# A change to a kernel

A Trainium2 kernel in raw Bass. Each change is traced through the code before it is run; then its result is given, and at the end why.

## The inputs

From the reference program:

~~~python
kernel_name = 'mk_seq_preln_d4_jaxref_r8_d91d40'
~~~

The reference program's inputs, by name, type and shape:

~~~text
L0_attn_x: float32 [4, 512, 128]
L0_attn_w_qkv: float32 [384, 128]
L0_attn_w_o: float32 [128, 128]
L0_ffn_q_node_w: float32 [15, 128]
L0_ffn_q_node_b: float32 [15]
L0_ffn_q_w1: float32 [16, 128, 64]
L0_ffn_q_b1: float32 [16, 64]
L0_ffn_q_w2: float32 [16, 64, 128]
L0_ffn_q_b2: float32 [16, 128]
L0_ffn_k_node_w: float32 [15, 128]
L0_ffn_k_node_b: float32 [15]
L0_ffn_k_w1: float32 [16, 128, 64]
L0_ffn_k_b1: float32 [16, 64]
L0_ffn_k_w2: float32 [16, 64, 128]
L0_ffn_k_b2: float32 [16, 128]
L0_ffn_v_node_w: float32 [15, 128]
L0_ffn_v_node_b: float32 [15]
L0_ffn_v_w1: float32 [16, 128, 64]
L0_ffn_v_b1: float32 [16, 64]
L0_ffn_v_w2: float32 [16, 64, 128]
L0_ffn_v_b2: float32 [16, 128]
L1_attn_Wq: float32 [128, 128]
L1_attn_Wk: float32 [128, 128]
L1_attn_Wv: float32 [128, 128]
L1_attn_Wout: float32 [128, 128]
L1_attn_bout: float32 [128]
L1_ffn_router_w: float32 [128, 16]
L1_ffn_router_b: float32 [16]
L1_ffn_w_gate: float32 [16, 128, 176]
L1_ffn_w_up: float32 [16, 128, 176]
L1_ffn_w_down: float32 [16, 176, 128]
L1_ffn_sw_gate: float32 [128, 176]
L1_ffn_sw_up: float32 [128, 176]
L1_ffn_sw_down: float32 [176, 128]
L2_attn_in_proj_w: float32 [256, 128]
L2_attn_conv_w: float32 [128, 1, 4]
L2_attn_conv_b: float32 [128]
L2_attn_x_proj_w: float32 [33, 128]
L2_attn_dt_proj_w: float32 [128, 1]
L2_attn_dt_proj_b: float32 [128]
L2_attn_A_log: float32 [128, 16]
L2_attn_out_proj_w: float32 [128, 128]
L2_ffn_Wg: float32 [128, 8]
L2_ffn_W1: float32 [8, 128, 256]
L2_ffn_W2: float32 [8, 128, 256]
L2_ffn_W3: float32 [8, 256, 128]
L3_attn_W_in: float32 [128, 128]
L3_attn_b_in: float32 [128]
L3_attn_W_gx: float32 [128, 128]
L3_attn_b_gx: float32 [128]
L3_attn_W_ga: float32 [128, 128]
L3_attn_b_ga: float32 [128]
L3_attn_a_param: float32 [128]
L3_attn_W_out: float32 [128, 128]
L3_attn_b_out: float32 [128]
L3_ffn_weight: float32 [8, 128, 128]
L3_ffn_bias: float32 [8, 128]
L3_ffn_router_weight: float32 [8, 128]
L3_ffn_router_bias: float32 [8]
~~~

## The kernel

This version passes the check below. Parts that the changes do not touch are left out, as marked.

~~~python
from contextlib import ExitStack
import numpy as np
import concourse.bass as bass
from concourse import mybir
F32 = mybir.dt.float32
BF16 = mybir.dt.bfloat16
U32 = mybir.dt.uint32
ALU = mybir.AluOpType
ACT = mybir.ActivationFunctionType
AX = mybir.AxisListType
P = 128
D = 128
NB, S = 4, 512
TT = S // P
# ... lines 15 to 22 left out
HEADS, DH = 16, 8
SCALE1 = float(DH ** (-0.25))
GROUPS = HEADS // 4
PARTS = 3
MROW = PARTS * PARTS * DH
# ... lines 28 to 39 left out
def shape_constants():
    bf = mybir.dt.np(BF16)
    eye = np.eye(P, dtype=np.float32)
    center = (eye - np.float32(1.0 / D)).astype(np.float32)
# ... lines 44 to 67 left out
    for j in range(4):
        sumspread[32 * j + DH, 32 * j:32 * j + 32] = 1.0
    before = np.triu(np.ones((P, P), np.float32), 1)
    iota = np.broadcast_to(np.arange(16, dtype=np.float32), (P, 16)).copy()
    row_of = np.arange(K1 * NTOK, dtype=np.float32).reshape(K1, NT, P).transpose(2, 0, 1).copy()
    return {
        "c_eye": eye, "c_center": center, "c_mean": mean, "c_ones": ones, "c_leafpath": leafpath.astype(bf),
# ... lines 75 to 77 left out
def build(nc, a, out):
    with ExitStack() as ctx:
        held = {}
        ctx.enter_context(nc.allow_non_contiguous_dma(reason="a bias goes one element to a partition"))
        def sb(name, shape, dt=F32):
            return ctx.enter_context(nc.sbuf_tensor("sb_" + name, shape, dt))
        def sem(name):
            if name not in held:
                held[name] = ctx.enter_context(nc.semaphore(name))
            return held[name]
        psum = ctx.enter_context(nc.psum_tensor("psum", [P, 8, S], F32))
        x = sb("x", [P, NB, S])
        h = sb("h", [P, NB, S])
        eye, center, mean, ones = (sb(n, [P, P]) for n in ("eye", "center", "mean", "ones"))
        sumspread, before, iota = sb("sumspread", [P, P]), sb("before", [P, P], BF16), sb("iota", [P, 16])
        row_of = sb("row_of", [P, K1, NT])
        row_at = sb("row_at", [P, 2, PT], U32)
        ones_b = sb("ones_b", [P, P], BF16)
        eye_b = sb("eye_b", [P, P], BF16)
        leafpath = sb("leafpath", [P, P], BF16)
        offpath = sb("offpath", [P, HCH, P], BF16)
        pick = sb("pick", [KSTACK, 32, P], BF16)
        eps = sb("eps", [P, 1])
        one = sb("one", [P, 1])
        WV0, WO0, WQ1, WK1, WV1, WO1, WX2, WZ2, WOUT2, WSSM, WROUT3, WNODE = range(12)
        wT = sb("wT", [P, 12, D])
        nodeT = wT[:, WNODE, :]
        WIDE = sb("wide", [P, 6 * LEAVES * LEAF_W])
        w1 = [WIDE[:, f * 1024:(f + 1) * 1024] for f in range(3)]
        w2 = [WIDE[:, (3 + f) * 1024:(4 + f) * 1024].rearrange("p (c o) -> p c o", c=HCH) for f in range(3)]
        w1_2 = WIDE[:, 0:2048].rearrange("p (e n) -> p e n", e=E2)
        w2_2 = WIDE[:, 2048:4096].rearrange("p (e n) -> p e n", e=E2)
        w3_2 = WIDE[:, 4096:6144].rearrange("p (e k n) -> p e k n", e=E2, k=2)
        b1 = sb("b1", [P, 3, HCH])
# ... lines 112 to 117 stand in the diff
        HI = 64
        shared_hi = sb("shared_hi", [P, HI + F1R])
        shared_down = sb("shared_down", [P, 2, D])
        gate_up, down_ = sb("gate_up", [P, 2, 2, 2 * F1]), sb("down", [P, 2, 2, 2, D])
        v32 = sb("v32", [P, TT, HEADS, 32])
        qstack = sb("qstack", [P, HEADS, S], BF16)
        kstack = sb("kstack", [P, HEADS, S], BF16)
        wconv = sb("wconv", [P, DCONV, D])
        conv_diag = sb("conv_diag", [P, DCONV, P])
        ygate = sb("ygate", [P, S])
        conv_w, conv_b = sb("conv_w", [P, DCONV]), sb("conv_b", [P, 1])
        dt_w, dt_b = sb("dt_w", [P, 1]), sb("dt_b", [P, 1])
        a_neg = sb("a_neg", [P, NSTATE])
        dt_rep = sb("dt_rep", [P, P])
        wg2 = sb("wg2", [P, E2])
        W_IN, W_GX, W_GA, W_OUT = range(4)
        w_3 = sb("w_3", [P, 4, D])
        b_3 = sb("b_3", [P, 4])
# ... lines 136 to 142 left out
        SCR = 15360
        scr = sb("scr", [P, SCR])
        def view(at, n, dt=F32):
            return scr[:, at:at + n] if dt is F32 else scr[:, at:at + n].bitcast(dt)
        squares = view(0, 2 * S).rearrange("p (r s) -> p r s", r=2)
        rstd = view(2 * S, NB * S).rearrange("p (b s) -> p b s", b=NB)
        squares_one, centered_one, rstd_one = (view(12800 + S * n, S) for n in range(3))
        wraw = view(4096, 12 * D).rearrange("p (n d) -> p n d", n=12)
        rows = view(8192, NB * TT * D).rearrange("p (t d) -> p t d", d=D)
        part_r, part_b = view(14336, S)[0:2 * NSTATE], view(14848, S // 2, BF16)[0:2 * NSTATE]
        hidden = view(0, 6 * S).rearrange("p (g f s) -> p g f s", g=2, f=3)
        probsT0 = view(3072, TT * S).rearrange("p (k s) -> p k s", k=TT)
        qT0, kT0, v0 = view(5120, S), view(5632, S), view(6144, S)
        probs0 = view(14336, 2 * S).rearrange("p (r s) -> p r s", r=2)
        leaf = view(8832, S)
        gates = view(9344, S, BF16).rearrange("p (r s) -> p r s", r=2)
        token_sum, value_sum, attn0 = (sb(n, [P, NB]) for n in ("token_sum", "value_sum", "attn0"))
        expT = view(0, 4096).rearrange("p (r j s) -> p r j s", r=2, j=4)
# ... lines 161 to 167 stand in the diff
        max_rows = view(7808, S, BF16).rearrange("p (r s) -> p r s", r=2)
        head_raw = view(8320, S)
        head_outs = [view(at, S) for at in (4096, 4608, 5120, 5632, 6144, 8832, 14336, 14848)]
        def head_out(n):
            return head_outs[n % len(head_outs)]
        MAX_BANKS, HEADS_BANK, MISC_BANK = (0, 1, 4, 5), 7, 6
        inverse = view(9344, S)
        UP2, PROD2, HID2, SPREAD2, HID_LAG, DOWN_LAG = 3, 8, 3, 8, 6, 8
        gact2, hid2, turned2, prod2, spread2 = (view(at, n * S).rearrange("p (r s) -> p r s", r=n)
                                                for at, n in ((0, UP2), (1536, HID2), (3072, NB), (6656, PROD2), (10752, SPREAD2)))
        NC2, N2 = 2 * E2, NB * 2 * E2
        def by_expert(at):
            return view(at, NT * E1).rearrange("p (t e) -> p t e", t=NT)
        def by_choice(n, dt=F32):
            return view(5632 + n * K1 * NT, K1 * NT, dt).rearrange("p (k t) -> p k t", k=K1)
        first1, second1 = (by_expert(4352 + 256 * n) for n in range(2))
        top1 = view(5376, NT * 8).rearrange("p (t k) -> p t k", t=NT)
        top1_at = view(5504, NT * 8, U32).rearrange("p (t k) -> p t k", t=NT)
# ... lines 186 to 249 left out
        q_bounce = nc.dram_tensor("q_bounce", [HEADS, PARTS, DH, S], BF16, kind="Internal").ap()
        k_bounce = nc.dram_tensor("k_bounce", [HEADS, PARTS, DH, S], BF16, kind="Internal").ap()
# ... lines 252 to 286 left out
        def run_tiles(engine, steps):
            per = 2 * PT
            def turn_of(u, begin):
                for c in range(per):
                    for k, step in enumerate(steps):
# ... lines 292 to 295 left out
                        elif not begin:
# ... lines 297 to 300 left out
            last = E1 // 4 - 1
            for c in range(len(steps) - 1):
                for k, step in enumerate(steps):
                    if step is not None and k > c:
                        step(last, per + c - k, per * last + per + c - k, False)
        block = ctx.enter_context(nc.Block())
        @block.sync
        def _(sp):
            sp.dma_start(eye[:], a["c_eye"]).then_inc(sem("input_loaded"), 16)
# ... lines 310 to 314 left out
            square = {WV0: a["L0_attn_w_qkv"][2 * D:3 * D, :], WO0: a["L0_attn_w_o"], WQ1: a["L1_attn_Wq"], WK1: a["L1_attn_Wk"],
                      WV1: a["L1_attn_Wv"], WO1: a["L1_attn_Wout"], WX2: a["L2_attn_in_proj_w"][0:D, :],
# ... lines 317 to 375 left out
            for g in range(GROUPS):
                for j in range(4):
                    head = 4 * g + j
                    load("woT_ready", woT[32 * j:32 * j + DH, g, :], wT[head * DH:(head + 1) * DH, WO1, :])
# ... lines 380 to 385 left out
            def stack(b, g):
                hs = slice(4 * g, 4 * g + 4)
                for j in range(PARTS):
                    rows_j = slice(PARTS * DH * j, PARTS * DH * (j + 1))
                    sp.dma_start(qstack[rows_j, hs, :], q_bounce[hs].rearrange("h i d s -> (i d) h s")).then_inc(stacked[g], 16)
                    for i in range(PARTS):
                        r = DH * (PARTS * j + i)
                        sp.dma_start(kstack[r:r + DH, hs, :], k_bounce[hs, j].rearrange("h d s -> d h s")).then_inc(stacked[g], 16)
# ... lines 394 to 399 left out
            def stack_batch(b, first, last):
                for g in range(GROUPS):
                    n = GROUPS * b + g
                    if g == 0 or not last:
# ... lines 404 to 406 left out
                    if g < GROUPS - 1 or not last:
                        stack_maxima(*((b, g + 1) if g < GROUPS - 1 else (b + 1, 0)))
                    if g == 0 and not last:
# ... lines 410 to 478 left out
                        picks3_loaded[2 * b + k][0], 16)
            orr = out.rearrange("(t p) d -> p t d", p=P)
            for b in range(NB):
                sp.wait_ge(sem("out_rows"), b + 1)
                sp.dma_start(orr[:, b * TT:(b + 1) * TT, :], rows[:, b * TT:(b + 1) * TT, :]).then_inc(sem("stored"), 16)
            sp.wait_ge(sem("stored"), 16 * NB)
        @block.gpsimd
        def _(pool):
            clears = [(wraw, 0.0), (b2[:], 0.0), (node_b[:], 0.0), (eps[:], EPS), (one[:], 1.0), (woT[:], 0.0),
                      (blank, 0.0), (shared_down[:], 0.0), (down_[:], 0.0), (v32[:], 0.0), (qstack[64:P, :, :], 0.0), (kstack[64:96, :, :], 0.0),
                      (kstack[96:P, :, :], 1.0), (wparts[:], 0.0), (ones_b[:], 1.0), (bias3[:], 0.0), (router1_row[:], 0.0),
                      (router3_row[:], 0.0), (shared_hi[:], 0.0)]
            assert len(clears) == N_CLEARED - 1
            for n, (t, value) in enumerate(clears):
                if n >= 1:
                    pool.wait_ge(sem("cleared"), n)
                pool.memset(t, value).then_inc(sem("cleared"), 1)
            pool.wait_ge(sem("cleared"), N_CLEARED - 1)
# ... lines 497 to 502 stand in the diff
            for p, part in enumerate(PARTS1):
                for b in part:
                    ts = slice(b * TT, (b + 1) * TT)
                    pool.wait_ge(sem("h_rows_ready"), b + 1)
                    nc.gpsimd.tensor_copy(h_rows[1][:, ts, 0:D], h_rows[0][:, ts, 0:D]).then_inc(sem("rows_doubled"), 1)
                    if b < NB - 1:
                        nc.gpsimd.tensor_tensor(x[:, b, :], x[:, b, :], h[:, b, :], ALU.add).then_inc(sem("h_added"), 1)
                pool.wait_ge(sem("rows_doubled"), part[-1] + 1)
                pool.wait_ge(setup, SETUP.index(f"places1_{p}") + 1)
                for t in range(NT)[tiles_of(part)]:
                    for k in range(K1):
                        nc.gpsimd.indirect_dma_start(
                            out=expert_in, out_offset=bass.IndirectOffsetOnAxis(ap=scatter_at[:, k, t:t + 1], axis=0),
                            in_=h_rows[k][:, t, :], in_offset=None, bounds_check=E1 * CAP - 1,
                            oob_is_err=False).then_inc(sem("scattered"), 16)
            nc.gpsimd.tensor_tensor(x[:, NB - 1, :], x[:, NB - 1, :], h[:, NB - 1, :], ALU.add).then_inc(sem("h_added"), 1)
            for q in range(NPAIR):
                pool.wait_ge(sem("rows_known"), q + 1)
# ... lines 521 to 542 left out
        def _(pe):
            def bank(n, m=S):
                return psum[:, n, 0:m]
            def mm(out_, w, r, start=True, stop=True, **kw):
                return nc.tensor.matmul(out_, w, r, start=start, stop=stop, **kw)
# ... lines 548 to 583 left out
            for b in range(NB):
                for t in range(TT):
                    m = nc.tensor.transpose(psum[:, b, t * P:(t + 1) * P], rows[:, b * TT + t, :], eye[:])
                m.then_inc(sem("x_turned"), 1)
            pe.wait_ge(sem("wraw_loaded"), 16 * (11 + 3))
            for k in range(3):
                for t in range(4):
                    m = nc.tensor.transpose(psum[:, 4 + k, t * P:(t + 1) * P], wraw[:, 4 * k + t, :], eye[:])
                m.then_inc(sem("w_turned"), 1)
            stage_norm(ATTN0)
            pe.wait_ge(sem("wT_ready"), 3)
            pe.wait_ge(sem("token_sums"), NB)
            mm(psum[:, 0, 0:NB], wT[:, WV0, :], token_sum[:]).then_inc(sem("attn0_mm"), 1)
            pe.wait_ge(sem("attn0_out"), 1)
            mm(psum[:, 1, 0:NB], wT[:, WO0, :], value_sum[:]).then_inc(sem("attn0_mm"), 1)
            def project_q(b, at=6):
                pe.wait_ge(ln_done, b + NB * ATTN1 + 1)
                mm(bank(at), wT[:, WQ1, :], h[:, b, :]).then_inc(sem("qkv1_done"), 1)
            def project_k(b, at=6):
# ... lines 603 to 614 stand in the diff
            def leaves(b):
                pe.wait_ge(sem("path_ready"), 2 * b + 1)
                mm(bank(7), leafpath[:], gates[:, b % 2, :]).then_inc(sem("nodes0"), 1)
            def up(b, c):
                if (b, c) == (0, HCH // 2):
                    pe.wait_ge(sem("trees_rest"), TREES_REST)
                for f in range(3):
                    if c >= 1:
                        pe.wait_ge(*hid_done(b, 3 * (c - 1) + f))
                    elif b >= 1:
                        pe.wait_ge(*hid_done(b - 1, n_hid - 3 + f))
                    mm(bank(f), w1[f][:, c * P:(c + 1) * P], h[:, b, :], True, False)
                if c == 0:
                    pe.wait_ge(sem("path_ready"), 2 * b + 1)
                for f in range(3):
                    rr = slice(32 * f, 32 * f + 32)
                    mm(bank(f), offpath[rr, c, :], gates[rr, b % 2, :], False, True, tile_position=(32 * f, 0)).then_inc(sem("hidden0"), 1)
            def down(b, c):
                for f in range(3):
# ... lines 634 to 657 left out
            def turn_probs(b, t, at):
                pe.wait_ge(sem("probs0"), b * TT + t + 1)
                for k in range(TT):
                    m = nc.tensor.transpose(psum[:, at, k * P:(k + 1) * P], probs0[:, t % 2, k * P:(k + 1) * P], eye[:])
# ... lines 662 to 668 left out
            def beside_trees(b, c):
# ... lines 670 to 683 left out
                            pe.wait_ge(sem("probsT0"), (b - 1) * TT + c - 2)
                        turn_probs(b - 1, c - 2, 7)
                    if 1 <= c <= 4:
                        if c == 1:
                            pe.wait_ge(x_ready, x_before(FFN0) + b - 1)
                            if b >= 2:
                                pe.wait_ge(sem("ln_logged"), NB * ATTN1 + b - 1)
                        else:
                            pe.wait_ge(sem("exp0"), (b - 1) * TT + c - 1)
                        score0(b - 1, c - 1, 6)
                    if c == 6:
                        attend0(b - 1, 6)
                if c == 6 and b < NB - 1:
                    nodes(b + 1)
                if c == 6 and b == NB - 1:
                    project_v(0, 7)
                if c == 7 and b >= 1:
                    center_one(ATTN1, b - 1, 6)
# ... lines 702 to 709 stand in the diff
                    pe.wait_ge(sem("q_step"), 2)
                    project_k(0, 7)
            center_one(FFN0, 0, 6)
            variance_one(FFN0, 0, 6)
            pe.wait_ge(sem("trees_loaded"), TREES_LOADED)
            nodes(0)
            for b in range(NB):
                for c in range(HCH):
                    up(b, c)
                    beside_trees(b, c)
                    if c >= 1:
                        down(b, c - 1)
                    elif b >= 1:
                        down(b - 1, HCH - 1)
            down(NB - 1, HCH - 1)
            variance_one(ATTN1, NB - 2, 6)
            def score_for_max(b, g, i, first):
                j, t = divmod(i, TT)
# ... lines 728 to 743 left out
                if i == 0:
                    pe.wait_ge(max_stacked[g], (b + 1) * 16 * PARTS)
                if i >= 2 or not first:
                    pe.wait_ge(sem("exp1"), n * GTILES + i - 1)
                mm(bank(2 + i % 2), kstack[:, 4 * g + j, kt * P:(kt + 1) * P], qstack[:, 4 * g + j, :]).then_inc(sem("scoresT1"), 1)
            def values(b, g, kt, first):
                n = GROUPS * b + g
                pe.wait_ge(sem("exp1"), n * GTILES + 4 * kt + 4)
                if kt == 0:
                    pe.wait_ge(sem("v_ready"), n + 1)
                    if not first:
                        pe.wait_ge(sem("head_raw_ready"), n)
                for j in range(4):
                    m = mm(psum[32 * j:32 * j + 32, HEADS_BANK, :], v32[:, kt, 4 * g + j, :], expT[:, kt % 2, j, :],
                           kt == 0, kt == TT - 1, tile_position=(0, 32 * j))
                m.then_inc(sem("keys_added"), 1)
            def spread_sums(b, g):
                n = GROUPS * b + g
# ... lines 762 to 767 stand in the diff
                m.then_inc(sem("attn_out1"), 1)
            def score1(p, at):
                part = PARTS1[p]
                n = TT * len(part)
                pe.wait_ge(ln_done, NB * FFN1 + part[-1] + 1)
                mm(psum[:, at, 0:n * E1].rearrange("p (t e) -> p t e", t=n), ones[:],
                   router1_row[:].unsqueeze(1).broadcast_to([P, n, E1]), True, False, skip_group_check=True)
                for i in range(n):
                    b, t = part[0] + i // TT, i % TT
                    m = mm(psum[:, at, i * E1:(i + 1) * E1], h[:, b, t * P:(t + 1) * P], router1[:],
                           False, i == n - 1, skip_group_check=True)
                m.then_inc(sem("route_scored"), 1)
            def turn_h(b, at):
                pe.wait_ge(ln_done, NB * FFN1 + b + 1)
                for t in range(TT):
                    m = nc.tensor.transpose(psum[:, at, t * P:(t + 1) * P], h[:, b, t * P:(t + 1) * P], eye[:])
                m.then_inc(sem("h_turned"), 1)
            def count1(p, at):
# ... lines 786 to 795 left out
            def attend_batch(b, first, last):
                def route_beside(g, kt):
# ... lines 798 to 802 left out
                    elif (g, kt) == (1, 2):
                        pe.wait_ge(sem("sums_logged"), n)
                        turn_h(0, MISC_BANK)
                    elif (g, kt) == (1, 3):
                        pe.wait_ge(sem("h_rows_ready"), 1)
                        turn_h(1, MISC_BANK)
                    elif (g, kt) == (2, 0):
# ... lines 810 to 812 left out
                    elif (g, kt) == (2, 2):
                        center_one(FFN1, 2, 4)
                    elif (g, kt) == (2, 3):
                        variance_one(FFN1, 2, 5)
                    elif (g, kt) == (3, 0):
# ... lines 818 to 820 left out
                def beside(g, kt):
                    n = GROUPS * b + g
                    if last:
# ... lines 824 to 829 left out
                        turn_maxima(b, 1)
                    elif (g, kt) == (0, 1) and not last:
                        pe.wait_ge(sem("max_rows_ready"), n + 2)
                        project_q(b + 1)
                    elif (g, kt) == (0, 2) and not last:
                        pe.wait_ge(sem("qparts_ready"), b + 2)
                        project_k(b + 1)
                    elif (g, kt) == (0, 3) and not first:
                        pe.wait_ge(*((setup, SETUP.index("logits1_0") + 1) if last else (sem("kparts_ready"), b + 2)))
                        spread_sums(b - 1, GROUPS - 1)
                    elif (g, kt) == (1, 0):
                        if not last:
                            pe.wait_ge(sem("kparts_ready"), b + 2)
                        if not first:
                            pe.wait_ge(sem("sums_logged"), n - 1)
                        turn_maxima(b, 2)
                    elif (g, kt) == (1, 1):
                        pe.wait_ge(sem("max_rows_ready"), n + 2)
                        spread_sums(b, 0)
# ... lines 849 to 856 stand in the diff
                    elif (g, kt) == (2, 2):
                        pe.wait_ge(sem("max_rows_ready"), n + 2)
                        spread_sums(b, 1)
                    elif (g, kt) == (2, 3) and not first and not last:
                        pe.wait_ge(sem("sums_logged"), n)
                        project_heads(b - 1, MISC_BANK)
                    elif (g, kt) == (3, 0) and not last:
                        if first:
                            pe.wait_ge(sem("sums_logged"), n - 1)
                        else:
                            pe.wait_ge(x_ready, x_before(ATTN1) + b)
                        turn_maxima(b + 1, 0)
                    elif (g, kt) == (3, 1):
                        pe.wait_ge(*((sem("sums_logged"), n - 1) if last else (sem("max_rows_ready"), n + 2)))
                        spread_sums(b, 2)
                    elif (g, kt) == (3, 2) and not first and not last:
                        pe.wait_ge(sem("sums_logged"), n)
                        center_one(FFN1, b - 1, MISC_BANK)
                    elif (g, kt) == (3, 3) and not first and not last:
                        variance_one(FFN1, b - 1, MISC_BANK)
                for g in range(GROUPS):
# ... lines 878 to 880 left out
                    for kt in range(TT):
                        for j in range(4):
                            i = 4 * kt + j
                            score(b, g, i, begin)
                            if g < 2 or not last:
# ... lines 886 to 888 left out
                            elif j == 1 and not begin:
# ... lines 890 to 985 left out
            def turn_in(u, c, n, begin):
# ... lines 987 to 991 left out
                nc.tensor.transpose(psum[:, c % 2, 0:P], x_in[:, r, c % PT, 0:D], eye[:]).then_inc(sem("x1_turned"), 1)
# ... lines 993 to 1000 left out
            def turn_hidden(u, c, n, begin):
# ... lines 1002 to 1004 left out
                for k in range(2):
                    m = nc.tensor.transpose(psum[:, 4 + c % 2, k * P:(k + 1) * P], hid_rows[:, c % 2, k * P:(k + 1) * P], eye[:])
# ... lines 1007 to 1022 left out
            def turn_back(b):
# ... lines 1024 to 1026 left out
                for t in range(TT):
                    m = nc.tensor.transpose(psum[:, 6 + b % 2, t * P:(t + 1) * P], gathered[:, b * TT + t, 0, :], eye[:])
# ... lines 1029 to 1037 left out
            def project_z(b):
# ... lines 1039 to 1041 left out
                mm(bank(2 + b % 2), wT[:, WZ2, :], h[:, b, :]).then_inc(sem("z_done"), 1)
# ... lines 1043 to 1049 left out
            def state_inputs(b):
# ... lines 1051 to 1053 left out
                mm(bank(7), wT[:, WSSM, :], xconv[:, b, :]).then_inc(sem("ssm_done"), 1)
# ... lines 1055 to 1106 left out
            def add_state(i):
                pe.wait_ge(sem("read_ready"), i + 1)
                mm(bank(6), eye[:], read[:, i % 2, :], i % NSTATE == 0, i % NSTATE == NSTATE - 1).then_inc(sem("y_added"), 1)
            def project_out(b):
# ... lines 1111 to 1113 left out
                mm(bank(OUT_BANKS[b]), wT[:, WOUT2, :], ygate[:]).then_inc(sem("batch_out"), 1)
# ... lines 1115 to 1164 left out
            def turn_weights2(b):
# ... lines 1166 to 1169 left out
                for t in range(TT):
                    m = nc.tensor.transpose(psum[0:E2, 6, t * P:(t + 1) * P], weight2[:, b * TT + t, :], eye[:])
# ... lines 1172 to 1206 left out
            def score4(part, at):
# ... lines 1208 to 1211 left out
                for k, b in enumerate(part):
                    for t in range(TT):
                        i = k * TT + t
                        m = mm(psum[:, at, i * E3:(i + 1) * E3], h[:, b, t * P:(t + 1) * P], wT[:, WROUT3, 0:E3],
# ... lines 1216 to 1278 left out
            def turn_out(b):
                pe.wait_ge(x_ready, x_before(FFN3) + b + 1)
                for t in range(TT):
                    m = nc.tensor.transpose(psum[:, TURN_BANKS[b], t * D:(t + 1) * D], x[:, b, t * P:(t + 1) * P], eye[:])
# ... lines 1283 to 1313 left out
        def _(act):
            def bank(n, m=S):
                return psum[:, n, 0:m]
            def f(out_, in_, func, **kw):
                return nc.scalar.activation(out_, in_, func, **kw)
# ... lines 1319 to 1329 left out
            def center_and_square_one(s, b, at):
                act.wait_ge(sem("ln_centered"), NB * s + b + 1)
                f(centered_one, bank(at), ACT.Copy)
# ... lines 1333 to 1336 left out
                act.wait_ge(sem("ln_logged"), NB * s + b + 1)
                f(rstd_one, rstd_one, ACT.Exp, scale=-0.5).then_inc(sem("ln_rstd"), 1)
            def layer_norm(s):
                n = NB * s
                nc.scalar.preload_act_table_set(LOG_EXP)
                for b in range(NB + 1):
                    if b < NB:
                        square(n, b)
                    if b >= 1:
                        deviation(n, b - 1)
            act.wait_ge(sem("cleared"), 5)
            for k in range(3):
                act.wait_ge(sem("w_turned"), k + 1)
                f(wT[:, 4 * k:4 * k + 4, :], bank(4 + k).rearrange("p (n d) -> p n d", n=4), ACT.Copy).then_inc(sem("wT_ready"), 1)
            layer_norm(ATTN0)
            act.wait_ge(sem("attn0_mm"), 1)
            f(value_sum[:], psum[:, 0, 0:NB], ACT.Copy).then_inc(sem("attn0_out"), 1)
            act.wait_ge(sem("attn0_mm"), 2)
            f(attn0[:], psum[:, 1, 0:NB], ACT.Copy).then_inc(sem("attn0_out"), 1)
# ... lines 1356 to 1364 stand in the diff
                f(hidden[:, c % 2, t, :], bank(t), ACT.Relu, bias=b1[:, t, c:c + 1]).then_inc(sem("hid_act"), 1)
            def copy_trees(b):
                for t, dst in enumerate((qT0, kT0, v0)):
                    act.wait_ge(sem("tree_out"), 3 * b + t + 1)
                    f(dst, bank(3 + t), ACT.Copy).then_inc(sem("qkv0_ready"), 1)
            def exp_scores(b, t, at):
                act.wait_ge(sem("shift0"), b * TT + t + 1)
                if t >= 2:
                    act.wait_ge(sem("probs_turned0"), b * TT + t - 1)
                f(probs0[:, t % 2, :], bank(at), ACT.Exp, bias=small[:, 1, t:t + 1], scale=SCALE0,
                  accum_out=small[:, 2, t:t + 1]).then_inc(sem("exp0"), 1)
            def copy_turned(b, t, at):
                act.wait_ge(sem("probs_turned0"), b * TT + t + 1)
                f(probsT0[:, :, t * P:(t + 1) * P], bank(at).rearrange("p (k q) -> p k q", k=TT),
                  ACT.Copy).then_inc(sem("probsT0"), 1)
            def beside_trees(b, c):
                if c == 0 and b >= 2:
                    deviation_one(ATTN1, b - 2, 6)
                if c == 0 and b >= 1:
                    copy_trees(b - 1)
                if b == 0 and c in (1, 3, 5):
                    center_and_square_one(FFN0, (c + 1) // 2, 6)
                if b == 0 and c in (2, 4, 6):
                    deviation_one(FFN0, c // 2, 6)
                if b >= 1 and 2 <= c <= 5:
# ... lines 1390 to 1397 stand in the diff
                for c in range(HCH):
                    for i in range(3 * c, 3 * c + 3):
                        if i % 2 == 0:
                            relu(b, i)
                    beside_trees(b, c)
            tail = NB - 1
            copy_trees(tail)
            deviation_one(ATTN1, tail - 1, 6)
            for t in range(TT):
                exp_scores(tail, t, 2 + t % 2)
                if t >= 1:
                    copy_turned(tail, t - 1, (6, 7)[(t - 1) % 2])
            copy_turned(tail, TT - 1, 7)
            center_and_square_one(ATTN1, tail, HEADS_BANK)
            def copy_max_rows(b, g):
                n = GROUPS * b + g
                act.wait_ge(sem("max_turned"), n + 1)
                if not (isinstance(b, int) and n < 2):
                    act.wait_ge(max_stacked[(g + 2) % GROUPS], (b + g // 2) * 16 * PARTS)
                f(max_rows[0:4 * PARTS, g % 2, :], psum[0:4 * PARTS, 6, :], ACT.Copy).then_inc(sem("max_rows_ready"), 1)
            def copy_heads(b, g):
                n = GROUPS * b + g
                act.wait_ge(sem("keys_added"), (n + 1) * TT)
                if not (isinstance(b, int) and n == 0):
                    act.wait_ge(sem("head_out_ready"), n)
                f(head_raw, bank(HEADS_BANK), ACT.Copy).then_inc(sem("head_raw_ready"), 1)
            def invert_sums(b, g):
                n = GROUPS * b + g
                act.wait_ge(sem("sums_spread"), n + 1)
                if not (isinstance(b, int) and n == 0):
                    act.wait_ge(sem("head_out_ready"), n)
# ... lines 1429 to 1435 left out
            def copy_h_rows(b, at):
                act.wait_ge(sem("h_turned"), b + 1)
                f(h_rows[0][:, b * TT:(b + 1) * TT, 0:D], bank(at).rearrange("p (t d) -> p t d", t=TT), ACT.Copy).then_inc(sem("h_rows_ready"), 1)
# ... lines 1439 to 1448 left out
                if (g, kt) == (2, 3):
                    deviation_one(FFN1, 2, 5)
                if (g, kt) == (3, 0):
                    copy_h_rows(2, 4)
                if (g, kt) == (3, 1):
                    exp_router(1)
            def exp_batch(b, first, last):
                for g in range(GROUPS):
                    n = GROUPS * b + g
                    begin = first and g == 0
                    for kt in range(TT):
                        for j in range(4):
                            i = 4 * kt + j
                            act.wait_ge(sem("scoresT1"), n * GTILES + i + 1)
                            if j == 0 and (kt >= 2 or not begin):
                                act.wait_ge(sem("keys_added"), n * TT + kt - 1)
                            f(expT[:, kt % 2, j, :], bank(2 + i % 2), ACT.Exp).then_inc(sem("exp1"), 1)
                        if kt == 0 and not begin:
# ... lines 1467 to 1474 stand in the diff
                            route_beside(g, kt)
                        if (g, kt) == (3, 2) and not first and not last:
                            center_and_square_one(FFN1, b - 1, MISC_BANK)
                        if (g, kt) == (3, 3) and not first and not last:
                            deviation_one(FFN1, b - 1, MISC_BANK)
            copy_max_rows(0, 0)
            deviation_one(ATTN1, NB - 1, HEADS_BANK)
            for b in range(NB):
                exp_batch(b, b == 0, b == NB - 1)
            copy_heads(NB - 1, GROUPS - 1)
            invert_sums(NB - 1, GROUPS - 1)
            center_and_square_one(FFN1, NB - 1, 7)
            deviation_one(FFN1, NB - 1, 6)
            def shared_gates(b):
                act.wait_ge(sem("shared_up"), 2 * b + 2)
                if b >= 1:
                    act.wait_ge(sem("shared_hid"), b)
                lo, _, hi = ((0, 4, 5), (2, 3, 1))[b % 2]
# ... lines 1493 to 1500 left out
            def copy_in(u, c, n, begin):
# ... lines 1502 to 1504 left out
                f(xT_in[:, c % 2, :], psum[:, c % 2, 0:P], ACT.Copy).then_inc(sem("xT1_ready"), 1)
# ... lines 1506 to 1510 left out
            def copy_out(u, c, n, begin):
# ... lines 1512 to 1515 left out
                f(y_rows[:, r, c % PT, :], psum[:, 6 + c % 2, 0:D], ACT.Copy).then_inc(sem("y1_ready"), 1)
# ... lines 1517 to 1548 left out
            for b in range(NB):
                conv_silu(b)
                gate_silu(b)
                if b == NB - 2:
                    take_step_size(0)
                    f(bc_raw, psum[0:2 * NSTATE, 7, :], ACT.Copy).then_inc(sem("dtv_ready"), 1)
# ... lines 1555 to 1559 left out
            def copy_and_square2(b):
                act.wait_ge(sem("ln_centered"), NB * FFN2 + b + 1)
                f(centered3, bank(OUT_BANKS[b]), ACT.Copy)
# ... lines 1563 to 1569 left out
            def take_b(i):
# ... lines 1571 to 1573 left out
                f(bcast_b[:, i % RB, :], bank(i % 2), ACT.Copy).then_inc(sem("b_spread"), 1)
# ... lines 1575 to 1599 left out
            def copy_weights2(b):
                act.wait_ge(sem("weights_turned2"), b + 1)
                f(turned2[0:E2, b, :], psum[0:E2, 6, :], ACT.Copy).then_inc(sem("turned2_ready"), 1)
# ... lines 1603 to 1607 left out
            def copy_and_square3(b, at):
                act.wait_ge(sem("ln_centered"), norm_of(ATTN3, b))
                f(centered3, bank(at), ACT.Copy)
# ... lines 1611 to 1642 left out
            def copy_rows4(b, at):
                act.wait_ge(sem("rows3_turned"), b + 1)
                f(chosen_rows[0:E3, b, :], psum[0:E3, at, :], ACT.Copy).then_inc(sem("rows3_ready"), 1)
            def copy_out(b):
                act.wait_ge(sem("x_turned"), NB + b + 1)
                f(rows[:, b * TT:(b + 1) * TT, :], bank((3, 5, 1, 2)[b]).rearrange("p (t d) -> p t d", t=TT),
                  ACT.Copy).then_inc(sem("out_rows"), 1)
# ... lines 1650 to 1725 left out
        def _(dve):
            v = nc.vector
            def bank(n, m=S):
                return psum[:, n, 0:m]
# ... lines 1730 to 1765 left out
            for b in range(2, NB):
                sum_tokens(b)
            dve.wait_ge(sem("attn0_out"), 2)
            for b in range(NB):
                v.tensor_scalar(x[:, b, :], x[:, b, :], attn0[:, b:b + 1], None, ALU.add).then_inc(x_ready, 1)
            def cut_step(k, b, tag, src, scale, parts, rem):
                if k >= 1:
                    dve.wait_ge(sem(tag + "_step"), b * PARTS + k)
                if k == 0:
                    v.tensor_scalar(parts(0), src, scale, None, ALU.mult).then_inc(sem(tag + "_step"), 1)
                elif k == 1:
                    v.scalar_tensor_tensor(rem, src, scale, parts(0), ALU.mult, ALU.subtract).then_inc(sem(tag + "_step"), 1)
                elif k == 2:
                    v.tensor_copy(parts(1), rem).then_inc(sem(tag + "_step"), 1)
                else:
                    v.tensor_tensor(parts(2), rem, parts(1), ALU.subtract).then_inc(sem(tag + "parts_ready"), 1)
            def cut(b, tag, src, scale, parts, rem):
                for k in range(PARTS + 1):
# ... lines 1784 to 1796 stand in the diff
                cut_step(k, b, "k", bank(at), SCALE1, lambda i: kparts[:, i, :], krem)
            def cut_q(b):
                for k in range(PARTS + 1):
                    cut_q_step(k, b, 6)
            def cut_k(b):
# ... lines 1802 to 1808 stand in the diff
                dve.wait_ge(sem("vtok_ready"), b + 1)
                if b >= 1:
                    dve.wait_ge(sem("keys_added"), (GROUPS * (b - 1) + g + 1) * TT)
                v.tensor_copy(v32[:, :, hs, 0:DH], vtok[:, :, hs, :]).then_inc(sem("v_ready"), 1)
            v.tensor_copy(eye_b[:], eye[:]).then_inc(setup, 1)
            normalize_one(FFN0, 0)
            dve.wait_ge(sem("trees_loaded"), TREES_LOADED)
            def go_right(b):
                dve.wait_ge(sem("nodes0"), 2 * b + 1)
                v.tensor_scalar(gates[:, b % 2, :], bank(7), node_b[:], 0.0, ALU.add, ALU.is_ge).then_inc(sem("path_ready"), 1)
            def reach_leaves(b):
                dve.wait_ge(sem("nodes0"), 2 * b + 2)
                v.tensor_scalar(leaf, bank(7), 0.0, None, ALU.is_equal).then_inc(sem("path_ready"), 1)
            def relu(b, i):
                c, t = divmod(i, 3)
                dve.wait_ge(sem("hidden0"), b * n_hid + i + 1)
                v.tensor_scalar(hidden[:, c % 2, t, :], bank(t), b1[:, t, c:c + 1], 0.0, ALU.add, ALU.max).then_inc(sem("hid_dve"), 1)
            def shift_scores(b, t, at):
                dve.wait_ge(sem("scores0"), b * TT + t + 1)
# ... lines 1828 to 1865 left out
                    values_by_token(0, 7)
            go_right(0)
            for b in range(NB):
                for c in range(HCH):
                    for i in range(3 * c, 3 * c + 3):
                        if i % 2 == 1:
                            relu(b, i)
                    beside_trees(b, c)
            def maximum(b, g, k):
                j, t = divmod(2 * k, TT)
                banks = psum[:, MAX_BANKS[2 * (k % 2)]:MAX_BANKS[2 * (k % 2)] + 2, :]
                dve.wait_ge(sem("scores1"), (GROUPS * b + g) * GTILES + 2 * k + 2)
                v.reduce_max(headmax[:, g % 2, t:t + 2, j], banks, AX.X).then_inc(sem("maxed"), 1)
            def cut_maxima(b, g):
                n = GROUPS * b + g
                dve.wait_ge(sem("maxed"), (n + 1) * GPAIRS)
                if not (isinstance(b, int) and n < 2):
                    dve.wait_ge(sem("max_turned"), n - 1)
                cut(n, "max", headmax[:, g % 2], -1.0, lambda i: maxparts[:, g % 2, :, i, :], maxrem[:, g % 2])
# ... lines 1885 to 1890 stand in the diff
                v.scalar_tensor_tensor(x[:, b, :], bank(at), bout1[:], x[:, b, :], ALU.add, ALU.add).then_inc(x_ready, 1)
            def each(per_tile, n):
                return per_tile.unsqueeze(2).broadcast_to([P, per_tile.shape[1], n])
            ROUTED = (top1, top1_at, expert_at, first1, second1)
            ROUTED1 = (top_r, top_r_at, expert_r, first_r, second_r)
            def best_values(st, scores, t0=0, nt=NT, to=ROUTED):
                for t in range(nt):
                    st.did(v.max(to[0][:, t0 + t, :], scores[:, t, :]))
                st.wait()
            def two_best(st, scores, n, t0=0, nt=NT, to=ROUTED):
                top, top_at, at, first, second = to
                for t in range(nt):
                    st.did(v.max_index(top_at[:, t0 + t, :], top[:, t0 + t, :], scores[:, t, :]))
                ts = slice(t0, t0 + nt)
                st.then(lambda: v.tensor_copy(at[:, :, ts], top_at[:, ts, 0:K1].rearrange("p t k -> p k t")))
                st.wait()
                experts = iota[:, 0:n].unsqueeze(1).broadcast_to([P, nt, n])
                for k, dst in enumerate((first, second)):
                    st.did(v.tensor_tensor(dst[:, ts, 0:n], experts,
# ... lines 1910 to 1984 left out
            def maxima_batch(b, first, last):
                for g in range(GROUPS):
                    ahead = (b, g + 2) if g < 2 else (b + 1, g - 2)
                    for kt in range(TT):
                        if g < 2 or not last:
# ... lines 1990 to 1993 left out
                        if (g, kt) == (0, 1) and not last:
                            cut_q(b + 1)
                        if (g, kt) == (0, 2) and not last:
# ... lines 1997 to 2001 left out
                        if (g, kt) == (2, 0) and not last:
# ... lines 2003 to 2005 left out
                        if last:
# ... lines 2007 to 2011 left out
                        if (g, kt) == (3, 0):
                            if not first and not last:
                                add_attention(b - 1, MISC_BANK)
                            if not last:
                                place_values(b + 1, 2)
                        if kt == 3 and (g < 2 or not last):
# ... lines 2018 to 2104 left out
            v.tensor_scalar(dt_rep[:], ones[:], wT[:, WSSM, 2 * NSTATE:2 * NSTATE + 1], None, ALU.mult).then_inc(setup, 1)
            dve.wait_ge(sem("act_setup"), 4)
            v.tensor_scalar(a_neg[:], a_neg[:], -1.0, None, ALU.mult).then_inc(setup, 1)
            for k in range(DCONV):
                m = v.tensor_scalar(conv_diag[:, k, :], eye[:], conv_w[:, k:k + 1], None, ALU.mult)
                if k == 0:
                    v.memset(ssm_wide[:, 0:P - BATCH_ROWS], 0.0)
                    v.memset(ssm_wide[:, P:2 * P - 2 * BATCH_ROWS], 0.0)
                    v.tensor_copy(ssm_wide[:, P - BATCH_ROWS:P], wT[:, WSSM, 0:BATCH_ROWS])
# ... lines 2114 to 2117 left out
            v.tensor_tensor(wconv[:], bank(0).rearrange("p (k d) -> p k d", k=DCONV),
                            wT[:, WX2, :].unsqueeze(1).broadcast_to([P, DCONV, D]), ALU.mult).then_inc(setup, 1)
# ... lines 2120 to 2356 left out
~~~

## The check

Each version is built for the chip and then run in the instruction-level simulator with its race detector on. The run must end, and the outputs must be finite and agree with the reference within bounds. A version can fail by a data race, a semaphore race, a deadlock, NaN or inf, wrong values, a read of memory that it has not written, or a refusal by the build. The simulator fills memory that was never written with NaN and refuses most reads of bytes that still belong to an earlier tile.

## Change 1, to the kernel above

~~~diff
--- before.py
+++ after.py
@@ -112,6 +112,7 @@
         b2 = sb("b2", [P, 3, D])
         node_b = sb("node_b", [P, 1])
         woT = sb("woT", [P, GROUPS, D])
+        heads = sb("heads", [P, 2, S])
         bout1 = sb("bout1", [P, 1])
         router1, router1_row = sb("router1", [P, E1]), sb("router1_row", [P, E1])
         shared_gate_up = sb("shared_gate_up", [P, 2 * P])
@@ -161,7 +162,7 @@
         qparts = view(9856, 768, BF16).rearrange("p (i s) -> p i s", i=PARTS)
         kparts = view(10624, 768, BF16).rearrange("p (i s) -> p i s", i=PARTS)
         qrem, krem = view(11392, S), view(11904, S)
-        vT1, vtok = view(6656, S), view(7168, S).rearrange("p (t h d) -> p t h d", t=TT, h=HEADS)
+        vtok = view(7168, S).rearrange("p (t h d) -> p t h d", t=TT, h=HEADS)
         headmax = view(7680, 2 * TT * 4).rearrange("p (r t j) -> p r t j", r=2, t=TT)
         maxrem = view(7712, 2 * TT * 4).rearrange("p (r t j) -> p r t j", r=2, t=TT)
         maxparts = view(7744, TT * PARTS * 4, BF16).rearrange("p (r t i j) -> p r t i j", r=2, t=TT, i=PARTS)
@@ -497,6 +498,15 @@
             pool.memset(v32[:, :, :, DH], 1.0).then_inc(sem("cleared"), 1)
             pool.wait_ge(sem("result_cleared"), 64)
             pool.memset(blank_rows[:, :, D], SKIP).then_inc(sem("blank_marked"), 1)
+            for b in range(NB - 1):
+                if b >= 2:
+                    pool.wait_ge(sem("attn_out1"), b - 1)
+                for g in range(GROUPS):
+                    n = GROUPS * b + g
+                    pool.wait_ge(sem("head_out_ready"), n + 1)
+                    for j in range(4):
+                        at = DH * (4 * g + j)
+                        pool.dma_start(heads[at:at + DH, b % 2, :], head_out(n)[32 * j:32 * j + DH, :]).then_inc(sem(f"heads_packed{b % 2}"), 16)
             pool.wait_ge(setup, SETUP.index("row_numbers") + 1)
             pool.wait_ge(sem("table_cleared"), 64)
             pool.wait_ge(sem("exp1"), NB * GROUPS * GTILES - GTILES // 2)
@@ -603,12 +613,9 @@
                 mm(bank(at), wT[:, WK1, :], h[:, b, :]).then_inc(sem("qkv1_done"), 1)
             def project_v(b, at=6):
                 pe.wait_ge(sem("kparts_ready"), b + 1)
-                mm(bank(at), wT[:, WV1, :], h[:, b, :]).then_inc(sem("qkv1_done"), 1)
-            def turn_v(b, at=6):
-                pe.wait_ge(sem("vT_ready"), b + 1)
                 for t in range(TT):
-                    m = nc.tensor.transpose(psum[:, at, t * P:(t + 1) * P], vT1[:, t * P:(t + 1) * P], eye[:])
-                m.then_inc(sem("v_turned"), 1)
+                    m = mm(psum[:, at, t * P:(t + 1) * P], h[:, b, t * P:(t + 1) * P], wT[:, WV1, :])
+                m.then_inc(sem("v_by_token"), 1)
             def nodes(b):
                 pe.wait_ge(ln_done, NB * FFN0 + b + 1)
                 mm(bank(7), nodeT, h[:, b, :]).then_inc(sem("nodes0"), 1)
@@ -702,8 +709,6 @@
                 if c == 7 and b == NB - 2:
                     pe.wait_ge(sem("path_ready"), 2 * b + 3)
                     project_q(0, 7)
-                if c == 7 and b == NB - 1:
-                    turn_v(0, 7)
                 if c == 0 and b >= 2:
                     variance_one(ATTN1, b - 2, 6)
                 if c == 0 and b == NB - 1:
@@ -762,6 +767,10 @@
                 pe.wait_ge(sem("head_raw_ready"), n + 1)
                 mm(bank(MISC_BANK), sumspread[:], head_raw).then_inc(sem("sums_spread"), 1)
             def project_heads(b, at):
+                if b < NB - 1:
+                    pe.wait_ge(sem(f"heads_packed{b % 2}"), 16 * 4 * GROUPS * (b // 2 + 1))
+                    mm(bank(at), wT[:, WO1, :], heads[:, b % 2, :]).then_inc(sem("attn_out1"), 1)
+                    return
                 pe.wait_ge(sem("head_out_ready"), GROUPS * b + GROUPS)
                 for g in range(GROUPS):
                     m = mm(bank(at), woT[:, g, :], head_out(GROUPS * b + g), g == 0, g == GROUPS - 1)
@@ -849,8 +858,6 @@
                     elif (g, kt) == (1, 2) and not last:
                         pe.wait_ge(sem("sums_logged"), n)
                         project_v(b + 1)
-                    elif (g, kt) == (1, 3) and not last:
-                        turn_v(b + 1)
                     elif (g, kt) == (2, 1):
                         pe.wait_ge(*((sem("h_rows_ready"), 2) if last else (sem("vtok_ready"), b + 2)))
                         turn_maxima(b, 3)
@@ -1356,9 +1363,6 @@
             center_and_square_one(FFN0, 0, 6)
             deviation_one(FFN0, 0, 6)
             act.wait_ge(sem("trees_loaded"), TREES_LOADED)
-            def copy_vT(b, at=6):
-                act.wait_ge(sem("qkv1_done"), 3 * b + 3)
-                f(vT1, bank(at), ACT.Copy).then_inc(sem("vT_ready"), 1)
             def relu(b, i):
                 c, t = divmod(i, 3)
                 act.wait_ge(sem("hidden0"), b * n_hid + i + 1)
@@ -1390,8 +1394,6 @@
                     copy_turned(b - 1, c - 2, 7)
                 if b >= 1 and 1 <= c <= 4:
                     exp_scores(b - 1, c - 1, 6)
-                if c == 6 and b == NB - 1:
-                    copy_vT(0, 7)
                 if c == 7 and b >= 1:
                     center_and_square_one(ATTN1, b - 1, 6)
             for b in range(NB):
@@ -1467,8 +1469,6 @@
                             copy_heads(*((b, g - 1) if g >= 1 else (b - 1, GROUPS - 1)))
                         if kt == (1 if g == 2 else 0) and (g < GROUPS - 1 or not last):
                             copy_max_rows(*((b, g + 1) if g < GROUPS - 1 else (b + 1, 0)))
-                        if kt == 2 and g == 1 and not last:
-                            copy_vT(b + 1)
                         if kt == (3, 1, 2, 1)[g] and not begin:
                             invert_sums(*((b, g - 1) if g >= 1 else (b - 1, GROUPS - 1)))
                         if last:
@@ -1784,13 +1784,13 @@
                     cut_step(k, b, tag, src, scale, parts, rem)
             def cut_q_step(k, b, at):
                 if k == 0:
-                    dve.wait_ge(sem("qkv1_done"), 3 * b + 1)
+                    dve.wait_ge(sem("qkv1_done"), 2 * b + 1)
                     if b >= 1:
                         dve.wait_ge(sem("bounced"), b * BOUNCES)
                 cut_step(k, b, "q", bank(at), SCALE1, lambda i: qparts[:, i, :], qrem)
             def cut_k_step(k, b, at):
                 if k == 0:
-                    dve.wait_ge(sem("qkv1_done"), 3 * b + 2)
+                    dve.wait_ge(sem("qkv1_done"), 2 * b + 2)
                     if b >= 1:
                         dve.wait_ge(sem("bounced"), b * BOUNCES)
                         dve.wait_ge(stacked[GROUPS - 1], b * STACKS)
@@ -1802,7 +1802,7 @@
                 for k in range(PARTS + 1):
                     cut_k_step(k, b, 6)
             def values_by_token(b, at=6):
-                dve.wait_ge(sem("v_turned"), b + 1)
+                dve.wait_ge(sem("v_by_token"), b + 1)
                 v.tensor_copy(vtok, bank(at).rearrange("p (t h d) -> p t h d", t=TT, h=HEADS)).then_inc(sem("vtok_ready"), 1)
             def place_values(b, g):
                 hs = slice(4 * g, 4 * g + 4)
@@ -1885,6 +1885,8 @@
             def divide_heads(b, g):
                 n = GROUPS * b + g
                 dve.wait_ge(sem("inverse_ready"), n + 1)
+                if n >= len(head_outs):
+                    dve.wait_ge(sem(f"heads_packed{b % 2}"), 16 * 4 * GROUPS * (b // 2))
                 v.tensor_tensor(head_out(n), head_raw, inverse, ALU.mult).then_inc(sem("head_out_ready"), 1)
             def add_attention(b, at):
                 dve.wait_ge(sem("attn_out1"), b + 1)
~~~

### Trace

1. Hunks in order.
- New SBUF `heads` [P, 2, S] F32, 4 KiB per partition.
- `vT1` (scr 6656..7167) is dropped; `vtok` stays at 7168.
- Pool gets a loop over b = 0, 1, 2 of 16 DMAs each, `head_out(n)` to `heads[:, b % 2]`, on `heads_packed0`/`heads_packed1`.
- PE: `project_v` becomes four matmuls with h as weights, signalling `v_by_token`; `turn_v` goes, with its two calls.
- PE: `project_heads` for b < 3 is one matmul from `heads` with `wT[:, WO1, :]`.
- ACT: `copy_vT` and its two calls go.
- DVE: `qkv1_done` targets become 2b+1 and 2b+2; `values_by_token` waits `v_by_token`; `divide_heads` waits `heads_packed` from n = 8.

2. Is V the same array? A matmul gives `lhsT.T @ rhs`. Formerly `wT[:, WV1, :]` against h gave [out, token], and a transpose gave [token, out]. Now `h[:, b, t*P:(t+1)*P]` is [D, 128 tokens] and `wT[:, WV1, :]` is [D, 128 out], so block t is [token, out] at columns 128t..128t+127. That is the `p (t h d)` layout which `vtok` reads. Both operands are F32 in SBUF and each output is 512 bytes of one 2 KiB bank.

3. Do four matmuls with start in one bank destroy each other? The Trainium skill's PSUM page says that `first_mm` clears the written bits of the bank, not its data. Each block is one matmul with disjoint columns and nothing accumulates afterwards, so all four survive. The increment sits on the fourth, and matmuls complete in program order.

4. `qkv1_done` counts. Increments are now only `project_q` and `project_k`: batch 0 gives 1, 2; batch 1 gives 3, 4; batch 3 gives 7, 8. Waits are 1/2, 3/4 and 7/8. Each k follows its q: `project_k(0, 7)` waits `q_step` 2, and `project_k(b + 1)` waits `qparts_ready` b+2. The numbers agree.

5. What did the removed waits order? In a middle batch b = 1, PE at (1, 2) waits `sums_logged` n = 5, which is `invert_sums(1, 0)` having read bank 6, and `kparts_ready` 3, which is the k cut having read it. Then `project_v(2)` writes bank 6. The next printed writer is `turn_maxima(b, 3)` at (2, 1), after `vtok_ready` b+2 = 3, hence after the DVE read. At (1, 3) PE writes nothing into bank 6 now. ACT's lost wait was for `project_v`, whose result ACT no longer reads.

6. First trip, bank 7: `project_v(0, 7)` at b = 3, c = 6 writes in the same place as the earlier `project_v`. The last bank-7 reader there is ACT's `copy_turned(2, 3, 7)`; PE runs `attend0(2, 6)`, which consumes probsT0, before `project_v`. The body of `attend0` is left out, but neither the order nor the bank is altered. The removed `turn_v(0, 7)` came after `center_one` at c = 7, so `center_one` did not lean on its wait; `down` and `variance_one` follow with their own inputs. DVE's read follows `v_by_token` 1. The later tail writes of bank 7 lie in left-out lines; they had to follow that same DVE read formerly too, and their waits are not in the diff.

7. Are the `heads` rows right? For g, j the source is rows 32j..32j+7 of `head_out(4b+g)` and the destination starts at 8(4g+j): 0, 8, ..., 120. Sixteen times eight fills all 128 partitions. `woT[32j.., g, :]` was loaded from `wT[head*DH..., WO1, :]` with head = 4g+j, so the contraction is equal, and `wT_ready` 3 was met by PE long before. The last batch keeps `woT`. The DMAs are SBUF to SBUF with the partition in dim 0, same dtype, which Pool may issue.

8. RAW: each pack follows `head_out_ready` n+1. PE then needs `heads_packed0` 256 for b = 0 (16*4*4*1), `heads_packed1` 256 for b = 1, `heads_packed0` 512 for b = 2. Sixteen DMAs at 16 give 256 exactly. DMAs complete in no fixed order, so a partial count would prove nothing, but only whole totals are waited on.

9. Can batch 2 increments fill batch 0's wait? Pool issues batch 2 only after `attn_out1` 1, which is PE finishing `project_heads(0)`, itself past 256. DVE's 256 at n = 8 comes before `head_out_ready` 9, which the first batch 2 pack needs. At n = 9..11 DVE waits 256 again with the count possibly at 320 or more, but that level was already reached on DVE at n = 8. The same wait on `attn_out1` protects `heads[:, 0]` from being overwritten under PE's read.

10. Slot reuse. Eight slots: n = 8..11 reuse slots 0..3, packed in batch 0, guarded by `heads_packed0` 256. n = 12..15 reuse slots 4..7, packed in batch 1, guarded by `heads_packed1` 256 (b // 2 = 1). Slots 0..3 (scr 4096..6143) later hold routing views such as `first1` at 4352. `add_attention(2, ...)` waits `attn_out1` 3, and PE signalled it after 512, so DVE work behind it is behind the pack reads. Reuse by others lies in left-out lines.

11. Does Pool's new waiting stall anyone? The printed Pool statements after the loop first wait `exp1` 16*GTILES - GTILES/2, deep in the last batch. The loop needs `head_out_ready` 12 (the divide of n = 11, whose copy and inversion fall in g = 0 of batch 3) and `attn_out1` 1 from batch 1's (2, 3). `project_heads(0)` at that place needs `head_out_ready` 4, which batch 1's (1, 0) supplies. No cycle shows. `blank_marked` still precedes the loop. The loop also sits behind `result_cleared` 64; the SP lines that signal it are left out, so their place cannot be traced.

12. Space: 4 KiB is added and several allocations are left out, so the total cannot be formed. Net semaphores are plus one; the count in use is likewise not visible. Names: no printed line still uses `vT1`, `vT_ready`, `v_turned`, `turn_v` or `copy_vT`.

13. Weighing: no fault follows from the printed lines. The riskiest new access is the pack DMA reading a `head_out` slot that DVE rewrites eight groups later; it is closed by `dve.wait_ge(sem(f"heads_packed{b % 2}"), 16 * 4 * GROUPS * (b // 2))`. Residual risk is in the unseen SBUF total and the unseen place of `result_cleared`. The forecast is that the version will pass.

Verdict before the run: it passes the check (chance of passing: 82 in 100).

### Result

The version passed the check. It also gave the right result on a Trainium2 chip.

## Why change 1 passed

A near version failed with a semaphore race:

~~~text
SemaphoreRace: PE (I-2791) waits for semaphore $154 heads_packed >= 256, which can be met by Pool (I-638) (incremented it to 16), Pool (I-639) (incremented it to 32), Pool (I-640) (incremented it to 48), Pool (I-641) (incremented it to 64), Pool (I-643) (incremented it to 80), Pool (I-644) (incremented it to 96), Pool (I-645) (incremented it to 112), Pool (I-646) (incremented it to 128), Pool (I-648) (incremented it to 144), Pool (I-649) (incremented it to 160), Pool (I-650) (incremented it to 176), Pool (I-651) (incremented it to 192), Pool (I-653) (incremented it to 208), Pool (I-654) (incremented it to 224), Pool (I-655) (incremented it to 240), Pool (I-656) (incremented it to 256) and al [cut]
~~~

From that version to this one:

~~~diff
--- before.py
+++ after.py
@@ -507,5 +507,5 @@
                     for j in range(4):
                         at = DH * (4 * g + j)
-                        pool.dma_start(heads[at:at + DH, b % 2, :], head_out(n)[32 * j:32 * j + DH, :]).then_inc(sem("heads_packed"), 16)
+                        pool.dma_start(heads[at:at + DH, b % 2, :], head_out(n)[32 * j:32 * j + DH, :]).then_inc(sem(f"heads_packed{b % 2}"), 16)
             pool.wait_ge(setup, SETUP.index("row_numbers") + 1)
             pool.wait_ge(sem("table_cleared"), 64)
@@ -769,5 +769,5 @@
             def project_heads(b, at):
                 if b < NB - 1:
-                    pe.wait_ge(sem("heads_packed"), 16 * 4 * GROUPS * (b + 1))
+                    pe.wait_ge(sem(f"heads_packed{b % 2}"), 16 * 4 * GROUPS * (b // 2 + 1))
                     mm(bank(at), wT[:, WO1, :], heads[:, b % 2, :]).then_inc(sem("attn_out1"), 1)
                     return
@@ -1887,5 +1887,5 @@
                 dve.wait_ge(sem("inverse_ready"), n + 1)
                 if n >= len(head_outs):
-                    dve.wait_ge(sem("heads_packed"), 16 * 4 * (n - len(head_outs) + 1))
+                    dve.wait_ge(sem(f"heads_packed{b % 2}"), 16 * 4 * GROUPS * (b // 2))
                 v.tensor_tensor(head_out(n), head_raw, inverse, ALU.mult).then_inc(sem("head_out_ready"), 1)
             def add_attention(b, at):
~~~

The easiest place to break was the pack count. Pool's wait `pool.wait_ge(sem("attn_out1"), b - 1)` applies only from `b >= 2`, so batch 1's packs may be issued while batch 0's are still in flight. The Trainium skill's DMA page says that DMAs do not complete in issue order, and that two in flight on one semaphore can fill each other's count.

In the near version all batches raised `heads_packed`. The message lists sixteen Pool increments, 16 to 256, as able to meet PE's `>= 256`, then is cut. The sixteen are likely batch 0's packs and the cut part batch 1's; the pair is not named. Batch 1 increments could then let PE read `heads[:, 0, :]` with a batch 0 row missing. DVE's `16 * 4 * (n - len(head_outs) + 1)`, 64 at n = 8, was a partial count with the same weakness, though the part of the message that is shown names only PE.

`sem(f"heads_packed{b % 2}")` separates batches 0 and 1. On `heads_packed0`, batch 2 is issued only after `attn_out1` 1, hence after PE passed 256; DVE passes 256 at n = 8, before the `head_out_ready` 9 that batch 2's first pack awaits. `heads_packed1` carries batch 1 alone, 256 in all. Every wait is now for a whole total. The near version on a chip: not run.

The trace in hindsight. The forecast was right. Step 9 decided it, with step 8's whole totals of 256 and 512: it asked whether batch 2 could fill batch 0's count, and closed that with `attn_out1` and `head_out_ready`. Step 10 closed slot reuse by the same totals. Step 11 passes over the printed waits on `row_numbers` and `table_cleared`, which stand between the loop and the `exp1` wait. Step 6 leaned on the left-out body of `attend0` and on unseen waits for later bank 7 writes; steps 10 to 12 left open other reuse of the slots, the place of `result_cleared`, the SBUF total and the semaphore count. The pass shows that the kernel builds, that the Pool loop does not stall, and that the checker finds no race in those places; the chip run gave the right result.

To carry over. When many DMAs share a semaphore, check at each wait that every increment which could have been issued by then belongs to the total waited for or is ordered after the increments that make up that total. Packs of the next batch need their own semaphore or an issue gated behind that wait or behind the completion of the packs it counts.
